# A change to a kernel

A Trainium2 kernel in raw Bass. Each change is traced through the code before it is run; then its result is given, and at the end why.

## The inputs

The reference program's inputs, by name, type and shape:

~~~text
x: float32 [16, 512, 512]
cond_256: float32 [16, 128]
mask_SxS_bk1: bool [512, 512]
L0_cond_Wq: float32 [512, 512]
L0_cond_Wk: float32 [512, 512]
L0_cond_Wv: float32 [512, 512]
L0_cond_Wo: float32 [512, 512]
L0_cond_rms_scale: float32 [512]
L0_cond_Wc: float32 [1024, 128]
L0_cond_bc: float32 [1024]
L0_ffn_rhs: float32 [512, 512]
~~~

## The kernel

This version passes the check below. Parts that the changes do not touch are left out, as marked.

~~~python
import concourse.bass as bass
from concourse import mybir
from contextlib import ExitStack
def adaln_ffn_kernel(nc, x, cond, mask, wq, wk, wv, wo, rms_scale, wc, bc, rhs, out):
    f32, f32r, bf16 = mybir.dt.float32, mybir.dt.float32r, mybir.dt.bfloat16
    u8, i32 = mybir.dt.uint8, mybir.dt.int32
    ALU, ACT, AX = mybir.AluOpType, mybir.ActivationFunctionType, mybir.AxisListType
    P = 128
    B, S, E = x.shape
    C = cond.shape[1]
    H = 16
    D = E // H
    ST, KC = S // P, E // P
    HG = P // D
    SCALE = float(D) ** -0.5
# ... lines 16 to 21 left out
    with ctx:
        def sb(name, shape, dt, scope=ctx):
            return scope.enter_context(nc.sbuf_tensor(name, shape, dt))
        def sem(name):
            return ctx.enter_context(nc.semaphore(name))
        def need(eng, s, value):
# ... lines 28 to 35 stand in the diff
        WT = sb("WT", [P, 4, 2, KC, E], f32r)
        WQ, WK, WV, WO = range(4)
        rhs_q = sb("rhs_q", [P, KC, E], bf16)
        rhs_scale = sb("rhs_scale", [P, E], f32)
        ident = sb("ident", [P, P], f32)
        ident_b = sb("ident_b", [P, P], bf16)
# ... lines 42 to 47 stand in the diff
        meansq = sb("meansq", [P, 2], f32)
        rinv = sb("rinv", [P, 2], f32)
        xm = sb("xm", [P, 2, E], f32)
# ... lines 51 to 53 left out
        yr = sb("yr", [P, E], f32)
# ... lines 55 to 59 left out
        t_wo, t_sq, t_v, t_rinv, t_xm, t_xn = (sem(f"t_{n}") for n in ("wo", "sq", "v", "rinv", "xm", "xn"))
        t_am, t_ls, t_rs, t_y, t_q, t_qtr, t_qT, t_ff, t_z, t_o = (
            sem(f"t_{n}") for n in ("am", "ls", "rs", "y", "q", "qtr", "qT", "ff", "z", "o"))
        t_gs = sem("t_gs")
        t_xr = [sem("t_xr0"), sem("t_xr1")]
        t_st = [sem("t_st0"), sem("t_st1")]
        def hi(m, k):
            return WT[:, m, 0, k, :]
        def lo(m, k):
            return WT[:, m, 1, k, :]
# ... lines 70 to 75 left out
        def tail_wo(pe, b, t, psum):
            last = product3(nc.tensor, psum[:, :], lambda c: O_hi[:, c, t * P:(t + 1) * P],
                            lambda c: O_lo[:, c, t * P:(t + 1) * P],
                            lambda c: hi(WO, c), lambda c: lo(WO, c), KC)
            last.then_inc(t_wo, 1)
        def tail_square(act, b, t, psum):
            act.wait_ge(t_wo, b * ST + t + 1)
            nc.scalar.activation(sq_junk[:, :], psum[:, :], ACT.Square,
                                 accum_out=ssq[:, t % 2:t % 2 + 1]).then_inc(t_sq, 1)
        def tail_rinv(pool, b, t):
            s = slice(t % 2, t % 2 + 1)
            pool.wait_ge(t_v, b * ST + t + 1)
            nc.gpsimd.tensor_tensor(rinv[:, s], meansq[:, s], minus_half[:, :], ALU.pow).then_inc(t_rinv, 1)
        def tail_meansq(dve, b, t):
            s = slice(t % 2, t % 2 + 1)
            dve.wait_ge(t_sq, b * ST + t + 1)
            nc.vector.tensor_scalar(meansq[:, s], ssq[:, s], 1.0 / E, EPS, ALU.mult, ALU.add).then_inc(t_v, 1)
        def tail_gain(dve, b, t, psum, batches_before):
            s = slice(t % 2, t % 2 + 1)
            dve.wait_ge(t_rinv, b * ST + t + 1)
            if t == 0:
                dve.wait_ge(t_gs, b * 16 + 16)
            need(dve, t_st[t % 2], b * 32 + 16 * (t // 2))
            nc.vector.scalar_tensor_tensor(xm[:, t % 2, :], psum[:, :], rinv[:, s], gain_shift[:, 0:E],
                                           ALU.mult, ALU.mult).then_inc(t_xm, 1)
        def tail_shift(pool, b, t):
            pool.wait_ge(t_xm, b * ST + t + 1)
            nc.gpsimd.tensor_tensor(xm[:, t % 2, :], xm[:, t % 2, :], gain_shift[:, E:2 * E],
                                    ALU.add).then_inc(t_xn, 1)
        def tail_scales(dve, b, t):
# ... lines 106 to 115 left out
        def tail_round(act, b, t):
            s = slice(t % 2, t % 2 + 1)
            act.wait_ge(t_rs, b * ST + t + 1)
            need(act, t_q, b * ST + t)
            nc.scalar.activation(yr[:, :], xm[:, t % 2, :], ACT.Identity, bias=rounder[:, :],
                                 scale=row_inv[:, s]).then_inc(t_y, 1)
        def tail_quant(dve, b, t):
            dve.wait_ge(t_y, b * ST + t + 1)
            need(dve, t_qtr, b * ST + t - 1)
            nc.vector.tensor_scalar(q[:, t % 2, :], yr[:, :], ROUND, None, ALU.subtract).then_inc(t_q, 1)
        def tail_q_transpose(pe, b, t, psum):
            pe.wait_ge(t_q, b * ST + t + 1)
            pb = psum[:, 0:E // 2].bitcast(bf16)
            for c in range(KC):
                last = nc.tensor.transpose(pb[:, c * P:(c + 1) * P], q[:, t % 2, c * P:(c + 1) * P], ident_b[:, :])
            last.then_inc(t_qtr, 1)
        def tail_q_copy(dve, b, t, psum):
            dve.wait_ge(t_qtr, b * ST + t + 1)
            need(dve, t_ff, b * ST + t - 1)
            pb = psum[:, 0:E // 2].bitcast(bf16)
            nc.vector.tensor_copy(qT[:, t % 2, :, :].rearrange("p c s -> p (c s)"), pb).then_inc(t_qT, 1)
        def tail_ffn(pe, b, t, psum):
            pe.wait_ge(t_qT, b * ST + t + 1)
            for c in range(KC):
                last = nc.tensor.matmul(psum[:, :], qT[:, t % 2, c, :], rhs_q[:, c, :],
                                        start=(c == 0), stop=(c == KC - 1))
            last.then_inc(t_ff, 1)
        def tail_dequant(dve, b, t, psum):
            dve.wait_ge(t_ff, b * ST + t + 1)
            nc.vector.scalar_tensor_tensor(xm[:, t % 2, :], psum[:, :], row_scale[:, t % 2:t % 2 + 1],
                                           rhs_scale[:, :], ALU.mult, ALU.mult).then_inc(t_z, 1)
        def tail_residual(pool, b, t):
            pool.wait_ge(t_z, b * ST + t + 1)
            pool.wait_ge(t_xr[t % 2], b * 32 + 16 * (t // 2) + 16)
            nc.gpsimd.tensor_tensor(xm[:, t % 2, :], xm[:, t % 2, :], xres[:, t % 2, :],
                                    ALU.add).then_inc(t_o, 1)
        def tail_load_residual(sp, b, t):
            src = x[b, t * P:(t + 1) * P, :]
            need(sp, t_o, b * ST + t - 1)
            stand_alone(sp)
            sp.dma_start(xres[:, t % 2, :], src).then_inc(t_xr[t % 2], 16)
        def tail_store(sp, b, t):
            dst = out[b, t * P:(t + 1) * P, :]
            sp.wait_ge(t_o, b * ST + t + 1)
            stand_alone(sp)
            sp.dma_start(dst, xm[:, t % 2, :]).then_inc(t_st[t % 2], 16)
        def tail_load_gains(sp, b):
            src = mod_rows[b].partition_broadcast(P)
            need(sp, t_xn, b * ST)
            stand_alone(sp)
            sp.dma_start(gain_shift[:, :], src).then_inc(t_gs, 16)
        w_in = [sem(f"w_in{i}") for i in range(5)]
# ... lines 168 to 175 stand in the diff
        flag = sb("flag", [1, 1], i32)
        valid = sb("valid", [P, 1], f32)
# ... lines 178 to 184 stand in the diff
        cond_e = sb("cond_e", [B, C], f32, scope)
        condT = sb("condT", [P, B], f32, scope)
        bc_s = sb("bc_s", [B, 2 * E], f32, scope)
        rms_s = sb("rms_s", [B, E], f32, scope)
        mod_s = sb("mod_s", [B, 2 * E], f32, scope)
        mask_b = sb("mask_b", [P, ST, S], bf16, scope)
        ones_b = sb("ones_b", [P, P], bf16, scope)
        ones_f = sb("ones_f", [P, P], f32, scope)
        r_amax = sb("r_amax", [P, KC], f32, scope)
        r_lscale = sb("r_lscale", [P, KC], f32, scope)
        r_linv = sb("r_linv", [P, KC], f32, scope)
        r_yr = sb("r_yr", [P, KC, E], f32, scope)
        r_qn = sb("r_qn", [P, KC, E], bf16, scope)
        r_dg = sb("r_dg", [P, KC, P], f32, scope)
        left = sb("left", [P, S], f32, scope)
        prod = sb("prod", [P, P], f32, scope)
        sums = sb("sums", [P, 8], f32, scope)
        sel0 = sb("sel0", [P, KC, D], f32, scope)
        weights = [wq, wk, wv, wo, rhs]
        with nc.Block() as block:
            @block.sync
# ... lines 206 to 224 stand in the diff
                    nc.gpsimd.memset(m[:, :], 0.0).then_inc(half_ready, 1)
                pool.wait_ge(half_ready, 2)
# ... lines 227 to 232 stand in the diff
                def linked(s, ins):
                    chain[0] += 1
                    ins.then_inc(s, 1)
                    dve.wait_ge(s, chain[0])
                nc.vector.memset(rounder[:, :], ROUND)
                nc.vector.memset(minus_half[:, :], -0.5)
                nc.vector.memset(ones_f[:, :], 1.0)
                nc.vector.memset(ones_b[:, :], 1.0).then_inc(const_ready, 1)
                nc.vector.memset(sel0[:, :, :], 0.0).then_inc(c_chain, 1)
                dve.wait_ge(c_chain, 1)
# ... lines 243 to 289 stand in the diff
                nc.vector.tensor_scalar(r_lscale[:, :], r_amax[:, :], TINY, 1.0 / QMAX, ALU.max, ALU.mult).then_inc(r_ls, 1)
                dve.wait_ge(r_ls, 1)
                nc.vector.reciprocal(r_linv[:, :], r_lscale[:, :]).then_inc(r_inv, 1)
# ... lines 293 to 367 stand in the diff
            q_mm, q_hi, q_lo = sem("q_mm"), sem("q_hi"), sem("q_lo")
            s_mm, s_mx, m_tr, m_cp = sem("s_mm"), sem("s_mx"), sem("m_tr"), sem("m_cp")
            a_mr = [sem("a_mr0"), sem("a_mr1")]
# ... lines 371 to 392 stand in the diff
            rden = sb("rden", [P, S], f32, fs)
# ... lines 394 to 406 stand in the diff
                return (j, g + 1) if g < 3 else (j + 1, 0)
            def wo_of(j, g):
                return (j - 1, g)
# ... lines 410 to 413 left out
            def tensor(pe):
# ... lines 415 to 417 left out
                        pe.wait_ge(s_mx, b * 8 + 2 * c + p + 1)
                def scores(j, g):
                    if not live(j):
# ... lines 421 to 428 stand in the diff
                        after_max(j, g, p)
                        for r in (2 * p, 2 * p + 1):
                            last = nc.tensor.matmul(bank[r][:, :], ks[0:KROWS, HG * g + r, :],
                                                    qs[0:KROWS, g % 2, r, :], start=True, stop=True)
# ... lines 433 to 441 left out
                def project_out(j, g, psum):
# ... lines 443 to 445 left out
                    if t == 0:
                        pe.wait_ge(n_olo, b * KC + KC)
                    tail_wo(pe, b, t, psum)
                def project_q(j, g, psum):
# ... lines 450 to 452 left out
                    if c == 0:
                        pe.wait_ge(x_lo, b * KC + KC)
# ... lines 455 to 574 left out
                B5, B6, B7 = bank[5:8]
                def step(j):
                    n = j + 1
                    for g in range(ST):
# ... lines 579 to 634 left out
                        if g == 1:
                            ffn(j, g, B7)
                            after_x(n, 0)
                        elif g == 3:
                            after_v(n)
                        project_out(j, g, B6)
# ... lines 641 to 647 stand in the diff
                        return
                    need(act, a_pv, j * KC + g)
                    need(act, a_den, j * KC + g)
                    for p in range(2):
                        act.wait_ge(a_st, j * 8 + 2 * g + p + 1)
                        heads = slice(2 * p, 2 * p + 2)
                        nc.scalar.activation(pr[:, heads, :], four_banks[:, heads, :], ACT.Exp,
                                             scale=SCALE).then_inc(a_ex, 1)
                def copy_maxima(j, g, psum):
# ... lines 657 to 661 left out
                    nc.scalar.activation(mrow[:, :], psum[0:HG, :], ACT.Copy).then_inc(m_cp, 1)
                def q_high(j, g, psum):
# ... lines 664 to 668 left out
                    nc.scalar.activation(qT_hi[:, c % 2, :], psum[:, :], ACT.Copy).then_inc(q_hi, 1)
                def x_high(b, k, psum):
                    if live(b):
                        act.wait_ge(x_tr, b * KC + k + 1)
                        nc.scalar.activation(xT_hi[:, k, :], psum[:, :], ACT.Copy).then_inc(x_hi, 1)
                def keys_high(b, psum):
                    if live(b):
                        act.wait_ge(k_xk, b + 1)
                        nc.scalar.activation(xk_hi[:, :, :].rearrange("p k t -> p (k t)"), psum[:, :],
                                             ACT.Copy).then_inc(k_xkhi, 1)
# ... lines 679 to 712 left out
                def output_high(b, g):
                    if live(b):
                        act.wait_ge(n_of, b * KC + g + 1)
                        if g == 0:
                            need(act, t_wo, b * ST)
                        nc.scalar.activation(O_hi[:, g, :], ou[:, g, :], ACT.Copy).then_inc(n_ohi, 1)
# ... lines 719 to 726 left out
                B5, B6, B7 = bank[5:8]
                def step(j):
                    n = j + 1
                    for g in range(ST):
# ... lines 731 to 759 left out
                        copy_maxima(j, g, B5)
                        square(j, g, B6 if g % 2 else B7)
                        if g == 0:
# ... lines 763 to 769 stand in the diff
                    if live(b):
                        for p in range(2):
                            tiles = slice(2 * p, 2 * p + 2)
                            dve.wait_ge(s_mm, b * 8 + 2 * c + p + 1)
                            nc.vector.reduce_max(mx[:, tiles, 0:HG],
                                                 four_banks[:, tiles, :].rearrange("p t (r k) -> p t r k", k=P),
                                                 AX.X).then_inc(s_mx, 1)
                def q_low(j, g, psum):
                    b, c = q_of(j, g)
                    if live(b):
                        dve.wait_ge(q_hi, b * KC + c + 1)
                        nc.vector.tensor_tensor(qT_lo[:, c % 2, :], psum[:, :], qT_hi[:, c % 2, :].bitcast(f32),
                                                ALU.subtract).then_inc(q_lo, 1)
                def x_low(b, k, psum):
                    if live(b):
                        dve.wait_ge(x_hi, b * KC + k + 1)
                        nc.vector.tensor_tensor(xT_lo[:, k, :], psum[:, :], xT_hi[:, k, :].bitcast(f32),
                                                ALU.subtract).then_inc(x_lo, 1)
                def keys_low(b, psum):
                    if live(b):
                        dve.wait_ge(k_xkhi, b + 1)
                        nc.vector.tensor_tensor(xk_lo[:, :, :].rearrange("p k t -> p (k t)"), psum[:, :],
                                                xk_hi[:, :, :].rearrange("p k t -> p (k t)").bitcast(f32),
                                                ALU.subtract).then_inc(k_xklo, 1)
                def k_low(b, psum):
                    if live(b):
                        dve.wait_ge(k_hi, b + 1)
                        nc.vector.tensor_tensor(kp[:, :, 2 * D:3 * D], psum[:, :].rearrange("p (h d) -> p h d", d=D),
                                                kn[:, :].rearrange("p (h d) -> p h d", d=D).bitcast(f32),
                                                ALU.subtract).then_inc(k_lo, 1)
# ... lines 800 to 814 left out
                def spread(b, g):
                    if live(b):
                        nc.vector.stream_shuffle(rdb[:, g, :], rden[:, :], [g] * 32).then_inc(n_sh, 1)
                def divide(b, g):
                    if live(b):
                        dve.wait_ge(n_sh, b * KC + g + 1)
                        if g == 0:
                            dve.wait_ge(a_ou, b * KC + KC)
                        nc.vector.tensor_tensor(ou[:, g, :], ou[:, g, :], rdb[:, g, :], ALU.mult).then_inc(n_of, 1)
# ... lines 824 to 835 left out
                def quant(j, g):
                    b, t = ffn_of(j, g)
                    if live(b):
                        tail_quant(dve, b, t)
                def q_copy(j, g, psum):
                    b, t = ffn_of(j, g)
                    if live(b):
                        tail_q_copy(dve, b, t, psum)
                def dequant(j, g, psum):
                    b, t = ffn_of(j, g)
# ... lines 846 to 855 stand in the diff
                        if g == 2:
                            x_low(n, 2, B5)
                            x_low(n, 3, B7)
# ... lines 859 to 887 left out
                        if g == 1:
                            x_low(n, 1, B7)
                        gain(j, g, B6 if g % 2 else B7)
                        if g == 0:
                            k_low(n, B6)
                        elif g == 3:
# ... lines 894 to 900 stand in the diff
                        pool.wait_ge(n_ohi, b * KC + g + 1)
                        nc.gpsimd.tensor_tensor(O_lo[:, g, :], ou[:, g, :], O_hi[:, g, :].bitcast(f32),
                                                ALU.subtract).then_inc(n_olo, 1)
                def step(j):
                    for g in range(ST):
# ... lines 906 to 909 left out
                        if live(b):
                            tail_rinv(pool, b, t)
                        if live(b) and g == 3:
                            tail_shift(pool, b, t)
                        b, t = ffn_of(j, g)
                        if live(b):
                            tail_residual(pool, b, t)
# ... lines 917 to 923 stand in the diff
                        src = x[b].rearrange("(t p) e -> p t e", p=P)
                        need(sp, x_tr, b * KC)
                        stand_alone(sp)
                        need(sp, k_xk, b)
                        stand_alone(sp)
                        sp.dma_start(xs[:, :, :], src).then_inc(x_in, 16)
                def send_maxima(j, g):
                    b, c = m_of(j, g)
                    if live(b):
                        sp.wait_ge(m_cp, b * KC + c + 1)
                        sp.dma_start(qs[3 * D:KROWS, c % 2, :, :].bitcast(f32),
                                     mrow[:, :].bitcast(f32)).then_inc(a_mr[c % 2], 16)
                def stack_q(j, g):
# ... lines 937 to 940 left out
                    for r in range(HG):
                        for i, part in enumerate((qT_hi, qT_lo, qT_hi)):
                            sp.dma_start(qs[i * D:(i + 1) * D, c % 2, r, :].bitcast(f32),
                                         part[r * D:(r + 1) * D, c % 2, :].bitcast(f32)).then_inc(a_qs[c % 2], 16)
                def residual(j, g):
                    b, t = ffn_of(j, g)
                    if live(b):
                        tail_load_residual(sp, b, t)
                def store(j, g):
                    b, t = ffn_of(j, g)
                    if live(b):
# ... lines 952 to 959 stand in the diff
                        if g == 0 and live(j - 1):
                            tail_load_gains(sp, j - 1)
# ... lines 962 to 968 stand in the diff
        def general_path():
            g_x, g_go, g_mask, g_mb = sem("g_x"), sem("g_go"), sem("g_mask"), sem("g_mb")
            g_xtr, g_xhi, g_xlo = sem("g_xtr"), sem("g_xhi"), sem("g_xlo")
            g_qk, g_qkc = sem("g_qk"), sem("g_qkc")
# ... lines 973 to 979 stand in the diff
            bias = sb("g_bias", [P, ST, S], f32, gs)
            sm = sb("g_sm", [P, 2, S], f32, gs)
            pr = sb("g_pr", [P, 2, S], f32, gs)
            pT = sb("g_pT", [P, 2, S], f32, gs)
            st4 = sb("g_st4", [P, 2, 4], f32, gs)
# ... lines 985 to 990 stand in the diff
                    sp.wait_ge(g_go, one)
                    stand_alone(sp)
                    sp.dma_start(xs[:, :, :], src).then_inc(g_x, 16)
# ... lines 994 to 1005 left out
                for s in range(2):
                    sp.wait_ge(t_st[s], 16 * B * ST // 2)
# ... lines 1008 to 1013 left out
            def scalar(act):
                with act.Fori(0, B) as b:
                    for k in range(KC):
                        act.wait_ge(g_xtr, b * KC + k + 1)
                        nc.scalar.activation(xT[0][:, k, :], bank[k % 2][:, :], ACT.Copy).then_inc(g_xhi, 1)
# ... lines 1019 to 1022 left out
                    for i in range(UNITS + 3):
                        if i < UNITS:
# ... lines 1025 to 1028 left out
                            nc.scalar.activation(pr[:, s, :], sm[:, s, :], ACT.Exp, bias=st4[:, s, 1:2],
                                                 scale=SCALE, accum_out=st4[:, s, 2:3]).then_inc(g_e, 1)
# ... lines 1031 to 1211 left out
~~~

## The check

Each version is built for the chip and then run in the instruction-level simulator with its race detector on. The run must end, and the outputs must be finite and agree with the reference within bounds. A version can fail by a data race, a semaphore race, a deadlock, NaN or inf, wrong values, a read of memory that it has not written, or a refusal by the build. The simulator fills memory that was never written with NaN and refuses most reads of bytes that still belong to an earlier tile.

## Change 1, to the kernel above

~~~diff
--- before.py
+++ after.py
@@ -28,8 +28,7 @@
             if not isinstance(value, int) or value > 0:
                 eng.wait_ge(s, value)
         def stand_alone(sp):
-            sp.wait_ge(setup_done, 1)
-        setup_done = sem("setup_done")
+            sp.wait_ge(x_in, 16)
         four_banks = ctx.enter_context(nc.psum_tensor("four_banks", [P, 4, 512], f32))
         bank = [four_banks[:, i, :] for i in range(4)] + [
             ctx.enter_context(nc.psum_tensor(f"bank{i}", [P, 512], f32)) for i in range(4, 8)]
@@ -42,6 +41,11 @@
         rounder = sb("rounder", [P, 1], f32)
         minus_half = sb("minus_half", [P, 1], f32)
         mask8 = sb("mask8", [P, ST, S], u8)
+        xs = sb("xs", [P, ST, E], f32)
+        x_in = sem("x_in")
+        kb = sb("kb", [P, KC, HG, P], f32r)
+        ks = sb("ks", [P, H, P], f32r)
+        mx = sb("mx", [P, ST, P], f32)
         gain_shift = sb("gain_shift", [P, 2 * E], f32)
         sq_junk = sb("sq_junk", [P, E], bf16)
         ssq = sb("ssq", [P, 2], f32)
@@ -168,8 +172,8 @@
         w_tr, w_hi, w_lo = sem("w_tr"), sem("w_hi"), sem("w_lo")
         small_in, mask_in, mod_out = sem("small_in"), sem("mask_in"), sem("mod_out")
         const_ready, half_ready = sem("const_ready"), sem("half_ready")
-        r_am, r_ls, r_inv, r_y, r_q, r_qtr, r_done = (sem(f"r_{n}") for n in ("am", "ls", "inv", "y", "q", "qtr", "done"))
-        r_diag, r_bc, r_scale = sem("r_diag"), sem("r_bc"), sem("r_scale")
+        r_tr, r_am, r_ls, r_inv, r_y, r_q, r_qtr = (sem(f"r_{n}") for n in ("tr", "am", "ls", "inv", "y", "q", "qtr"))
+        r_diag, r_bc, r_scale, r_cp = sem("r_diag"), sem("r_bc"), sem("r_scale"), sem("r_cp")
         c_exp, c_chain, c_tr, c_cp = sem("c_exp"), sem("c_chain"), sem("c_tr"), sem("c_cp")
         c_wtr, c_wcp, c_mm, c_mod = sem("c_wtr"), sem("c_wcp"), sem("c_mm"), sem("c_mod")
         m_bf, m_cnt, m_chain, flag_ready = sem("m_bf"), sem("m_cnt"), sem("m_chain"), sem("flag_ready")
@@ -178,7 +182,7 @@
         gather = sb("gather", [P, P], f32)
         valid_sel = sb("valid_sel", [P, KC, D], f32)
         scope = ExitStack()
-        stage = sb("stage", [P, 2, KC, E], f32, scope)
+        stage = sb("stage", [P, 5, KC, E], f32, scope)
         wcs = sb("wcs", [P, 2 * KC, C], f32, scope)
         wcT = sb("wcT", [P, 2 * E], f32, scope)
         cond_s = sb("cond_s", [B, C], f32, scope)
@@ -206,19 +210,19 @@
             def _(sp):
                 def natural(w):
                     return w.rearrange("(c p) n -> p c n", p=P)
-                sp.dma_start(stage[:, 0, :, :], natural(wq)).then_inc(w_in[0], 16)
+                for i in (4, 0):
+                    sp.dma_start(stage[:, i, :, :], natural(weights[i])).then_inc(w_in[i], 16)
+                sp.dma_start(mask8[:, :, :], natural(mask)).then_inc(mask_in, 16)
                 sp.dma_start(stage[:, 1, :, :], natural(wk)).then_inc(w_in[1], 16)
-                sp.dma_start(mask8[:, :, :], natural(mask)).then_inc(mask_in, 16)
                 sp.dma_start(cond_s[:, :], cond).then_inc(small_in, 16)
                 sp.dma_start(wcs[:, :, :], natural(wc)).then_inc(small_in, 16)
                 sp.dma_start(bc_s[:, :], bc.rearrange("(o n) -> o n", o=1).partition_broadcast(B)).then_inc(small_in, 16)
                 sp.dma_start(rms_s[:, :], rms_scale.rearrange("(o n) -> o n", o=1).partition_broadcast(B)).then_inc(small_in, 16)
-                for i in range(2, 5):
-                    sp.wait_ge(w_tr, 4 * (i - 1))
-                    sp.dma_start(stage[:, i % 2, :, :], natural(weights[i])).then_inc(w_in[i], 16)
+                for i in (2, 3):
+                    sp.dma_start(stage[:, i, :, :], natural(weights[i])).then_inc(w_in[i], 16)
+                sp.dma_start(xs[:, :, :], x[0].rearrange("(t p) e -> p t e", p=P)).then_inc(x_in, 16)
                 sp.wait_ge(c_mod, 3)
                 sp.dma_start(mod_rows.rearrange("b o n -> (b o) n"), mod_s[:, :]).then_inc(mod_out, 16)
-                sp.wait_ge(mod_out, 16)
             @block.gpsimd
             def _(pool):
                 for m in (ident, ident_b):
@@ -227,6 +231,8 @@
                 for m in (ident, ident_b):
                     nc.gpsimd.affine_select(out=m[:, :], in_=m[:, :], compare_op=ALU.not_equal, fill=1.0,
                                             base=0, pattern=[[-1, P]], channel_multiplier=1).then_inc(const_ready, 1)
+                pool.wait_ge(const_ready, 3)
+                nc.gpsimd.memset(ks[3 * D:3 * D + 1, :, :].bitcast(f32), -1.0).then_inc(const_ready, 1)
             @block.vector
             def _(dve):
                 chain = [0]
@@ -243,47 +249,10 @@
                 for g in range(KC):
                     nc.vector.memset(sel0[:, g, g:g + 1], 1.0)
                 nc.vector.memset(sel0[:, 0, KC:D], 1.0).then_inc(c_chain, 1)
-                dve.wait_ge(mask_in, 16)
-                nc.vector.tensor_copy(mask_b[:, :, :], mask8[:, :, :]).then_inc(m_bf, 1)
-                dve.wait_ge(c_exp, 1)
-                linked(m_chain, nc.vector.tensor_scalar_add(cond_e[:, :], cond_e[:, :], 1.0))
-                linked(m_chain, nc.vector.reciprocal(cond_e[:, :], cond_e[:, :]))
-                nc.vector.tensor_tensor(cond_s[:, :], cond_s[:, :], cond_e[:, :], ALU.mult).then_inc(c_cp, 1)
-                dve.wait_ge(c_tr, 1)
-                nc.vector.tensor_copy(condT[:, :], bank[4][:, 0:B]).then_inc(c_cp, 1)
-                for h in range(2):
-                    dve.wait_ge(c_wtr, h + 1)
-                    nc.vector.tensor_copy(wcT[:, h * E:(h + 1) * E], bank[5 + h][:, :]).then_inc(c_wcp, 1)
-                dve.wait_ge(c_mm, 2)
-                nc.vector.tensor_tensor(mod_s[:, E:2 * E], bank[5][0:B, :], bc_s[:, 0:E], ALU.add).then_inc(c_mod, 1)
-                nc.vector.tensor_tensor(mod_s[:, 0:E], bank[6][0:B, :], bc_s[:, E:2 * E], ALU.add).then_inc(c_mod, 1)
-                dve.wait_ge(c_mod, 2)
-                nc.vector.scalar_tensor_tensor(mod_s[:, 0:E], mod_s[:, 0:E], 1.0, rms_s[:, :],
-                                               ALU.add, ALU.mult).then_inc(c_mod, 1)
-                dve.wait_ge(m_cnt, 1)
-                last_keys = slice(S - P, S)
-                linked(m_chain, nc.vector.tensor_scalar(left[:, :], bank[7][:, :], -1.0, float(S), ALU.mult, ALU.add))
-                linked(m_chain, nc.vector.tensor_tensor(prod[:, :], bank[7][:, last_keys], left[:, last_keys], ALU.mult))
-                nc.vector.reduce_sum(sums[:, 0:1], left[:, 0:S - P], AX.X)
-                nc.vector.reduce_sum(sums[:, 2:3], left[:, last_keys], AX.X)
-                linked(m_chain, nc.vector.reduce_sum(sums[:, 1:2], prod[:, :], AX.X))
-                nc.vector.tensor_tensor(flag[:, :], sums[0:1, 0:1], sums[0:1, 1:2], ALU.add).then_inc(flag_ready, 1)
-                linked(m_chain, nc.vector.tensor_scalar(sums[:, 3:4], sums[:, 2:3], float(S), None, ALU.max))
-                linked(m_chain, nc.vector.reciprocal(sums[:, 4:5], sums[:, 3:4]))
-                linked(m_chain, nc.vector.tensor_scalar(valid[:, :], bank[4][:, 32:33], -1.0 / S, 1.0, ALU.mult, ALU.add))
-                linked(m_chain, nc.vector.scalar_tensor_tensor(prod[:, :], bank[7][:, last_keys], sums[:, 4:5],
-                                                               ident[:, :], ALU.mult, ALU.add))
-                nc.vector.tensor_scalar(gather[:, :], prod[:, :], valid[:, :], None, ALU.mult)
-                dve.wait_ge(c_chain, 2)
-                nc.vector.tensor_scalar(valid_sel[:, :, :], sel0[:, :, :], valid[:, :], None, ALU.mult)
-                for m in range(4):
-                    for k in range(KC):
-                        u = 4 * m + k
-                        dve.wait_ge(w_hi, u + 1)
-                        nc.vector.tensor_tensor(lo(m, k), bank[u % 4][:, :], hi(m, k).bitcast(f32),
-                                                ALU.subtract).then_inc(w_lo, 1)
+                nc.vector.memset(kb[:, :, :, :].bitcast(f32), 0.0)
+                nc.vector.memset(mx[:, :, :], 0.0)
                 for c in range(KC):
-                    dve.wait_ge(w_tr, 17 + c)
+                    dve.wait_ge(r_tr, c + 1)
                     nc.vector.tensor_reduce(r_amax[:, c:c + 1], bank[c][:, :], AX.X, ALU.max,
                                             apply_absolute_value=True).then_inc(r_am, 1)
                 dve.wait_ge(r_am, KC)
@@ -293,75 +262,131 @@
                 for c in range(KC):
                     last = nc.vector.tensor_scalar(r_dg[:, c, :], ident[:, :], r_lscale[:, c:c + 1], None, ALU.mult)
                 last.then_inc(r_diag, 1)
+                def low_parts(m):
+                    for k in range(KC):
+                        u = KC * m + k
+                        dve.wait_ge(w_hi, u + 1)
+                        nc.vector.tensor_tensor(lo(m, k), bank[4 + k][:, :], hi(m, k).bitcast(f32),
+                                                ALU.subtract).then_inc(w_lo, 1)
+                low_parts(WQ)
                 for c in range(KC):
                     dve.wait_ge(r_y, c + 1)
                     nc.vector.tensor_scalar(r_qn[:, c, :], r_yr[:, c, :], ROUND, None, ALU.subtract).then_inc(r_q, 1)
+                dve.wait_ge(mask_in, 16)
+                nc.vector.tensor_copy(mask_b[:, :, :], mask8[:, :, :]).then_inc(m_bf, 1)
                 dve.wait_ge(r_bc, 1)
-                nc.vector.tensor_copy(rhs_scale[:, :], bank[4][:, :]).then_inc(r_scale, 1)
+                nc.vector.tensor_copy(rhs_scale[:, :], bank[0][:, :]).then_inc(r_scale, 1)
                 for k in range(KC):
                     dve.wait_ge(r_qtr, k + 1)
-                    last = nc.vector.tensor_copy(rhs_q[:, k, :], bank[k][:, 0:E // 2].bitcast(bf16))
-                last.then_inc(setup_done, 1)
+                    nc.vector.tensor_copy(rhs_q[:, k, :],
+                                          bank[(k + 1) % KC][:, 0:E // 2].bitcast(bf16)).then_inc(r_cp, 1)
+                dve.wait_ge(c_exp, 1)
+                linked(m_chain, nc.vector.tensor_scalar_add(cond_e[:, :], cond_e[:, :], 1.0))
+                linked(m_chain, nc.vector.reciprocal(cond_e[:, :], cond_e[:, :]))
+                nc.vector.tensor_tensor(cond_s[:, :], cond_s[:, :], cond_e[:, :], ALU.mult).then_inc(c_cp, 1)
+                low_parts(WK)
+                dve.wait_ge(c_tr, 1)
+                nc.vector.tensor_copy(condT[:, :], bank[1][:, 0:B]).then_inc(c_cp, 1)
+                for h in range(2):
+                    dve.wait_ge(c_wtr, h + 1)
+                    nc.vector.tensor_copy(wcT[:, h * E:(h + 1) * E], bank[2 + h][:, :]).then_inc(c_wcp, 1)
+                dve.wait_ge(m_cnt, 1)
+                last_keys = slice(S - P, S)
+                linked(m_chain, nc.vector.tensor_scalar(left[:, :], bank[0][:, :], -1.0, float(S), ALU.mult, ALU.add))
+                linked(m_chain, nc.vector.tensor_tensor(prod[:, :], bank[0][:, last_keys], left[:, last_keys], ALU.mult))
+                nc.vector.reduce_sum(sums[:, 0:1], left[:, 0:S - P], AX.X)
+                nc.vector.reduce_sum(sums[:, 2:3], left[:, last_keys], AX.X)
+                linked(m_chain, nc.vector.reduce_sum(sums[:, 1:2], prod[:, :], AX.X))
+                nc.vector.tensor_tensor(flag[:, :], sums[0:1, 0:1], sums[0:1, 1:2], ALU.add).then_inc(flag_ready, 1)
+                linked(m_chain, nc.vector.tensor_scalar(sums[:, 3:4], sums[:, 2:3], float(S), None, ALU.max))
+                linked(m_chain, nc.vector.reciprocal(sums[:, 4:5], sums[:, 3:4]))
+                linked(m_chain, nc.vector.tensor_scalar(valid[:, :], bank[1][:, 32:33], -1.0 / S, 1.0, ALU.mult, ALU.add))
+                linked(m_chain, nc.vector.scalar_tensor_tensor(prod[:, :], bank[0][:, last_keys], sums[:, 4:5],
+                                                               ident[:, :], ALU.mult, ALU.add))
+                nc.vector.tensor_scalar(gather[:, :], prod[:, :], valid[:, :], None, ALU.mult)
+                dve.wait_ge(c_chain, 2)
+                nc.vector.tensor_scalar(valid_sel[:, :, :], sel0[:, :, :], valid[:, :], None, ALU.mult)
+                low_parts(WV)
+                dve.wait_ge(c_mm, 2)
+                nc.vector.tensor_tensor(mod_s[:, E:2 * E], bank[2][0:B, :], bc_s[:, 0:E], ALU.add).then_inc(c_mod, 1)
+                nc.vector.tensor_tensor(mod_s[:, 0:E], bank[3][0:B, :], bc_s[:, E:2 * E], ALU.add).then_inc(c_mod, 1)
+                dve.wait_ge(c_mod, 2)
+                nc.vector.scalar_tensor_tensor(mod_s[:, 0:E], mod_s[:, 0:E], 1.0, rms_s[:, :],
+                                               ALU.add, ALU.mult).then_inc(c_mod, 1)
+                low_parts(WO)
             @block.scalar
             def _(act):
-                act.wait_ge(small_in, 64)
-                nc.scalar.activation(cond_e[:, :], cond_s[:, :], ACT.Exp, scale=-1.0).then_inc(c_exp, 1)
-                for m in range(4):
-                    for k in range(KC):
-                        u = 4 * m + k
-                        act.wait_ge(w_tr, u + 1)
-                        nc.scalar.activation(hi(m, k), bank[u % 4][:, :], ACT.Copy).then_inc(w_hi, 1)
+                def high_part(m, k):
+                    act.wait_ge(w_tr, KC * m + k + 1)
+                    nc.scalar.activation(hi(m, k), bank[4 + k][:, :], ACT.Copy).then_inc(w_hi, 1)
+                high_part(WQ, 0)
+                high_part(WQ, 1)
                 act.wait_ge(r_inv, 1)
-                act.wait_ge(const_ready, 3)
                 for c in range(KC):
                     nc.scalar.activation(r_yr[:, c, :], bank[c][:, :], ACT.Identity, bias=rounder[:, :],
                                          scale=r_linv[:, c:c + 1]).then_inc(r_y, 1)
+                high_part(WQ, 2)
+                high_part(WQ, 3)
+                act.wait_ge(small_in, 64)
+                nc.scalar.activation(cond_e[:, :], cond_s[:, :], ACT.Exp, scale=-1.0).then_inc(c_exp, 1)
+                for m in (WK, WV, WO):
+                    for k in range(KC):
+                        high_part(m, k)
             @block.tensor
             def _(pe):
                 pe.wait_ge(const_ready, 3)
+                def transposed(m, k, psum):
+                    for c in range(KC):
+                        last = nc.tensor.transpose(psum[:, c * P:(c + 1) * P],
+                                                   stage[:, m, c, k * P:(k + 1) * P], ident[:, :])
+                    return last
+                def weight(m):
+                    pe.wait_ge(w_in[m], 16)
+                    for k in range(KC):
+                        if m:
+                            pe.wait_ge(w_lo, KC * (m - 1) + k + 1)
+                        transposed(m, k, bank[4 + k]).then_inc(w_tr, 1)
+                pe.wait_ge(w_in[4], 16)
+                for k in range(KC):
+                    transposed(4, k, bank[k]).then_inc(r_tr, 1)
+                weight(WQ)
+                pe.wait_ge(r_diag, 1)
+                pe.wait_ge(r_q, KC)
+                nc.tensor.matmul(bank[0][:, :], ones_f[:, :], r_dg[:, :, :].rearrange("p c n -> p (c n)"),
+                                 start=True, stop=True).then_inc(r_bc, 1)
+                for k in range(KC):
+                    if k == KC - 1:
+                        pe.wait_ge(r_scale, 1)
+                    pb = bank[(k + 1) % KC][:, 0:E // 2].bitcast(bf16)
+                    for c in range(KC):
+                        last = nc.tensor.transpose(pb[:, c * P:(c + 1) * P], r_qn[:, c, k * P:(k + 1) * P], ident_b[:, :])
+                    last.then_inc(r_qtr, 1)
+                weight(WK)
                 pe.wait_ge(m_bf, 1)
+                pe.wait_ge(r_cp, KC)
                 for s in range(ST):
-                    nc.tensor.matmul(bank[7][:, :], ones_b[:, :], mask_b[:, s, :], start=(s == 0), stop=(s == ST - 1))
+                    nc.tensor.matmul(bank[0][:, :], ones_b[:, :], mask_b[:, s, :], start=(s == 0), stop=(s == ST - 1))
                 for s in range(ST):
-                    last = nc.tensor.matmul(bank[4][:, 32:33], mask_b[:, s, S - P:S], ones_b[:, 0:1],
+                    last = nc.tensor.matmul(bank[1][:, 32:33], mask_b[:, s, S - P:S], ones_b[:, 0:1],
                                             start=(s == 0), stop=(s == ST - 1))
                 last.then_inc(m_cnt, 1)
                 pe.wait_ge(c_cp, 1)
-                nc.tensor.transpose(bank[4][:, 0:B], cond_s[:, :], ident[0:B, 0:B]).then_inc(c_tr, 1)
+                nc.tensor.transpose(bank[1][:, 0:B], cond_s[:, :], ident[0:B, 0:B]).then_inc(c_tr, 1)
                 for h in range(2):
                     for c in range(KC):
-                        last = nc.tensor.transpose(bank[5 + h][:, c * P:(c + 1) * P], wcs[:, h * KC + c, :], ident[:, :])
+                        last = nc.tensor.transpose(bank[2 + h][:, c * P:(c + 1) * P], wcs[:, h * KC + c, :], ident[:, :])
                     last.then_inc(c_wtr, 1)
+                weight(WV)
                 pe.wait_ge(c_cp, 2)
                 pe.wait_ge(c_wcp, 2)
                 for h in range(2):
-                    nc.tensor.matmul(bank[5 + h][0:B, :], condT[:, :], wcT[:, h * E:(h + 1) * E],
+                    nc.tensor.matmul(bank[2 + h][0:B, :], condT[:, :], wcT[:, h * E:(h + 1) * E],
                                      start=True, stop=True).then_inc(c_mm, 1)
-                for m in range(5):
-                    pe.wait_ge(w_in[m], 16)
-                    for k in range(KC):
-                        u = 4 * m + k
-                        if u >= 4:
-                            pe.wait_ge(w_lo, u - 3)
-                        for c in range(KC):
-                            last = nc.tensor.transpose(bank[u % 4][:, c * P:(c + 1) * P],
-                                                       stage[:, m % 2, c, k * P:(k + 1) * P], ident[:, :])
-                        last.then_inc(w_tr, 1)
-                pe.wait_ge(r_diag, 1)
-                pe.wait_ge(flag_ready, 1)
-                pe.wait_ge(m_chain, 9)
-                nc.tensor.matmul(bank[4][:, :], ones_f[:, :], r_dg[:, :, :].rearrange("p c n -> p (c n)"),
-                                 start=True, stop=True).then_inc(r_bc, 1)
-                pe.wait_ge(r_q, KC)
-                for k in range(KC):
-                    pb = bank[k][:, 0:E // 2].bitcast(bf16)
-                    for c in range(KC):
-                        last = nc.tensor.transpose(pb[:, c * P:(c + 1) * P], r_qn[:, c, k * P:(k + 1) * P], ident_b[:, :])
-                    last.then_inc(r_qtr, 1)
+                weight(WO)
         scope.close()
         KROWS = 3 * D + 1
         def fast_path():
-            x_in, x_tr, x_hi, x_lo = sem("x_in"), sem("x_tr"), sem("x_hi"), sem("x_lo")
+            x_tr, x_hi, x_lo = sem("x_tr"), sem("x_hi"), sem("x_lo")
             k_xk, k_xkhi, k_xklo, k_mm, k_hi, k_lo, k_kp, k_kt, k_kba, k_kbv, k_st, k_ks = (
                 sem(f"k_{n}") for n in ("xk", "xkhi", "xklo", "mm", "hi", "lo", "kp", "kt", "kba", "kbv", "st", "ks"))
             v_mm, v_cp = sem("v_mm"), sem("v_cp")
@@ -371,22 +396,17 @@
             a_qs = [sem("a_qs0"), sem("a_qs1")]
             a_st, a_ex, a_pv, a_den, a_ou = (sem(f"a_{n}") for n in ("st", "ex", "pv", "den", "ou"))
             n_rec, n_sh, n_of, n_ohi, n_olo = (sem(f"n_{n}") for n in ("rec", "sh", "of", "ohi", "olo"))
-            f_init = sem("f_init")
             fs = ExitStack()
-            xs = sb("xs", [P, ST, E], f32, fs)
             xT_hi = sb("xT_hi", [P, KC, S], f32r, fs)
             xT_lo = sb("xT_lo", [P, KC, S], f32r, fs)
             xk_hi = sb("xk_hi", [P, KC, P], f32r, fs)
             xk_lo = sb("xk_lo", [P, KC, P], f32r, fs)
             kp = sb("kp", [P, H, 3 * D], f32r, fs)
             kn = sb("kn", [P, E], f32r, fs)
-            ks = sb("ks", [P, H, P], f32r, fs)
-            kb = sb("kb", [P, KC, HG, P], f32r, fs)
             v = sb("v", [P, E], f32, fs)
             qT_hi = sb("qT_hi", [P, 2, S], f32r, fs)
             qT_lo = sb("qT_lo", [P, 2, S], f32r, fs)
             qs = sb("qs", [P, 2, HG, S], f32r, fs)
-            mx = sb("mx", [P, ST, P], f32, fs)
             mrow = sb("mrow", [HG, S], f32r, fs)
             pr = sb("pr", [P, HG, S], f32, fs)
             ou = sb("ou", [P, KC, S], f32, fs)
@@ -394,13 +414,14 @@
             rdb = sb("rdb", [P, KC, S], f32, fs)
             def live(b):
                 return not isinstance(b, int) or 0 <= b < B
-            def steps(eng, step):
+            def steps(eng, step, finish):
                 for j in (-1, 0, 1):
                     step(j)
                 with eng.Fori(2, B - 2) as j:
                     step(j)
-                for j in (B - 2, B - 1, B, B + 1):
+                for j in (B - 2, B - 1):
                     step(j)
+                finish(B - 1)
             def q_of(j, g):
                 return (j, g + 2) if g < 2 else (j + 1, g - 2)
             def m_of(j, g):
@@ -421,8 +442,6 @@
                         return
                     if g == 0:
                         pe.wait_ge(k_ks, 2 * j + 2)
-                        if isinstance(j, int) and j == 0:
-                            pe.wait_ge(f_init, 1)
                     pe.wait_ge(a_qs[g % 2], j * 384 + 192 * (g // 2 + 1))
                     pe.wait_ge(a_mr[g % 2], j * 32 + 16 * (g // 2 + 1))
                     for p in range(2):
@@ -641,7 +660,21 @@
                         if g == 1:
                             after_dequant(j, g)
                             x_transposes(n, 1, B7)
-                steps(pe, step)
+                def finish(b):
+                    tail_q_transpose(pe, b - 1, ST - 1, B7)
+                    tail_ffn(pe, b - 1, ST - 1, B7)
+                    pe.wait_ge(n_olo, b * KC + KC)
+                    for t in range(ST):
+                        tail_wo(pe, b, t, bank[t])
+                    pe.wait_ge(m_cp, b * KC + KC)
+                    pe.wait_ge(t_xm, b * ST)
+                    pe.wait_ge(t_z, b * ST)
+                    for t in range(ST):
+                        tail_q_transpose(pe, b, t, B7)
+                        if t >= 2:
+                            pe.wait_ge(t_z, b * ST + t - 1)
+                        tail_ffn(pe, b, t, bank[5 + t % 2])
+                steps(pe, step, finish)
             def scalar(act):
                 def exponentials(j, g):
                     if not live(j):
@@ -763,7 +796,17 @@
                             k_high(n, B6)
                         elif g == 1:
                             x_high(n, 1, B7)
-                steps(act, step)
+                def finish(b):
+                    output_high(b, 0)
+                    tail_round(act, b - 1, ST - 1)
+                    for c in range(1, KC):
+                        output_high(b, c)
+                    for t in range(ST + 1):
+                        if t < ST:
+                            tail_square(act, b, t, bank[t])
+                        if t:
+                            tail_round(act, b, t - 1)
+                steps(act, step, finish)
             def vector(dve):
                 def maxima(j, g):
                     b, c = q_of(j, g)
@@ -846,10 +889,6 @@
                     if live(b):
                         tail_dequant(dve, b, t, psum)
                 B5, B6, B7 = bank[5:8]
-                nc.vector.memset(kb[:, :, :, :].bitcast(f32), 0.0)
-                nc.vector.memset(mx[:, :, :], 0.0)
-                nc.vector.memset(ks[3 * D:KROWS, :, :].bitcast(f32), -1.0).then_inc(f_init, 1)
-                dve.wait_ge(f_init, 1)
                 def step(j):
                     n = j + 1
                     for g in range(ST):
@@ -894,7 +933,29 @@
                             spread(j, 0)
                             divide(j, 0)
                             spread(j, 1)
-                steps(dve, step)
+                def finish(b):
+                    tail_scales(dve, b - 1, ST - 1)
+                    divide(b, 1)
+                    tail_quant(dve, b - 1, ST - 1)
+                    spread(b, 2)
+                    tail_q_copy(dve, b - 1, ST - 1, B7)
+                    divide(b, 2)
+                    spread(b, 3)
+                    divide(b, 3)
+                    tail_dequant(dve, b - 1, ST - 1, B7)
+                    for t in range(ST + 2):
+                        if t < ST:
+                            tail_meansq(dve, b, t)
+                            tail_gain(dve, b, t, bank[t], 0)
+                        if t >= 1 and t <= ST:
+                            tail_q_copy(dve, b, t - 1, B7)
+                        if t < ST:
+                            tail_scales(dve, b, t)
+                        if t >= 1 and t <= ST:
+                            tail_dequant(dve, b, t - 1, bank[5 + (t - 1) % 2])
+                        if t < ST:
+                            tail_quant(dve, b, t)
+                steps(dve, step, finish)
             def gpsimd(pool):
                 def output_low(b, g):
                     if live(b):
@@ -917,7 +978,17 @@
                         b, t = wo_of(j, g)
                         if live(b) and g != 3:
                             tail_shift(pool, b, t)
-                steps(pool, step)
+                def finish(b):
+                    for c in range(KC):
+                        output_low(b, c)
+                    tail_residual(pool, b - 1, ST - 1)
+                    for t in range(ST + 1):
+                        if t < ST:
+                            tail_rinv(pool, b, t)
+                            tail_shift(pool, b, t)
+                        if t:
+                            tail_residual(pool, b, t - 1)
+                steps(pool, step, finish)
             def sync(sp):
                 def load_x(b):
                     if live(b):
@@ -952,8 +1023,6 @@
                         tail_store(sp, b, t)
                 def step(j):
                     for g in range(ST):
-                        if isinstance(j, int) and j == -1 and g == 0:
-                            load_x(0)
                         if g == 2:
                             load_x(j + 2)
                         residual(j, g)
@@ -962,7 +1031,17 @@
                         send_maxima(j, g)
                         stack_q(j, g)
                         store(j, g)
-                steps(sp, step)
+                def finish(b):
+                    tail_load_residual(sp, b - 1, ST - 1)
+                    tail_load_gains(sp, b)
+                    tail_load_residual(sp, b, 0)
+                    tail_store(sp, b - 1, ST - 1)
+                    for t in range(ST):
+                        if t + 1 < ST:
+                            tail_load_residual(sp, b, t + 1)
+                        tail_store(sp, b, t)
+                sp.wait_ge(mod_out, 16)
+                steps(sp, step, finish)
                 for s in range(2):
                     sp.wait_ge(t_st[s], 16 * B * ST // 2)
             return fs, sync, gpsimd, scalar, vector, tensor
@@ -973,7 +1052,6 @@
             g_s, g_sm, g_mx, g_nb, g_e, g_rl, g_pn, g_tr, g_pt, g_pv, g_ohi, g_olo = (
                 sem(f"g_{n}") for n in ("s", "sm", "mx", "nb", "e", "rl", "pn", "tr", "pt", "pv", "ohi", "olo"))
             gs = ExitStack()
-            xs = sb("g_xs", [P, ST, E], f32, gs)
             xT = [sb(f"g_xT{i}", [P, KC, S], f32r, gs) for i in range(2)]
             qk = sb("g_qkT", [P, 2, KC, S], f32, gs)
             v = sb("g_v", [P, ST, E], f32, gs)
@@ -985,6 +1063,8 @@
             UNITS = H * ST
             units = [(n // (HG * ST), n // ST % HG, n % ST) for n in range(UNITS)]
             def sync(sp):
+                sp.wait_ge(mod_out, 16)
+                sp.wait_ge(x_in, 16)
                 with sp.Fori(0, B) as b:
                     src = x[b].rearrange("(t p) e -> p t e", p=P)
                     one = b + 1
~~~

### Trace

1. Hunks, in order.
- `stand_alone` waits on `x_in` 16; `setup_done` goes.
- `xs`, `x_in`, `kb`, `ks`, `mx` move to the outer scope.
- Setup semaphores gain `r_tr`, `r_cp`.
- `stage` grows from 2 to 5 slots.
- The sync block loads five weights and x[0]; its last `mod_out` wait goes.
- gpsimd sets row 3*D of `ks`.
- Vector, scalar and tensor setup is reordered: rhs, mask and cond in banks 0-3, weights in banks 4-7.
- The fast path drops `f_init` and the four buffers and adds `finish` per engine. Both paths wait `mod_out` on sync only.

2. Space. Widths give E = S = 512, ST = KC = HG = 4, D = 32, C = 128. `stage` grows by 24 KiB, and 26 KiB moves outward: `xs` 8, `kb` 8, `ks` 8, `mx` 2. Fast-path total is unchanged. The old fast scope is 108 KiB; the new setup scope is about 81 KiB plus the 26 moved, 107. Setup therefore peaks no higher than the fast path of the passing kernel. No refusal for space follows.

3. gpsimd. `const_ready` reaches 3 from `ones_b` and two `affine_select`s; the pool waits for 3 before the fourth increment, so waits for 3 stay unambiguous. Row 96 is a quadrant start, SBUF, one row: legal. Who orders it before the scores matmul, now that `f_init` is gone? Nobody waits for 4. Only the end of the `nc.Block()` could join the engines; its code is not printed.

4. Setup banks. Banks 0-3 hold rhs. `r_bc` overwrites bank 0 after `r_q` 4, which follows all `r_y` and `r_am`. Transposes for k=0,1,2 use banks 1,2,3; k=3 uses bank 0 after `r_scale`. Mask counts reuse bank 0 after `r_cp` 4. `cond` enters bank 1 columns 0:B beside column 32, and the vector engine reads both after `c_tr`. Banks 2-3 are rewritten for `c_mm` after `c_wcp` 2. Each reuse has a wait.

5. Setup for a cycle. scalar: WQ 0, 1, then `r_inv`, `r_y`, WQ 2, 3. vector: `r_inv` comes before `low_parts(WQ)`, which needs `w_hi` 3 and 4, after `r_y`. tensor issues all of WQ with no `w_lo` wait. Next, `weight(WK)` needs `w_lo` 1-4, done. `m_bf` precedes `r_bc` on the vector queue. scalar waits `small_in` 64 before WK, and those loads depend on nothing. Forward progress holds. `rounder` is covered for scalar by `r_inv`, which the same vector queue raises later.

6. `stand_alone`. The first x load raises `x_in` to 16; the next load on sync waits `x_tr` 4, so it cannot contribute to that first 16. The later trivial waits pass.

7. `finish`, b = B-1. tensor: banks 0-3 are free after `n_olo`, since that follows `a_ou`. B7 at t is rewritten after `t_qT` of t-1. `bank[5 + t % 2]` at t=2 waits `t_z` b*4+1, i.e. dequant 0, which the vector queue does in iteration 1. `tail_gain` at t=2 needs the store of t=0, reached through pool residual 0, in pool iteration 1. sync loads residual (b-1,3), gains, residual (b,0), then stores: each `need` is met by pool work already queued. `ssq` slot 0 is rewritten by square 2 after round 0, hence after meansq 0. No deadlock appears.

8. The moved wait: `sp.wait_ge(mod_out, 16)` was in the setup block; now the DMA `mod_rows... <- mod_s` may be in flight when setup ends. `mod_s` belongs to `scope`, closed before the fast buffers are allocated. Which buffer takes its bytes? From the common base: `stage` 40960, `wcs` to 45056, `wcT` to 49152, `cond_s` and `cond_e` to 50176, `condT` 4B more, `bc_s` to 54272+4B, `rms_s` to 56320+4B, so `mod_s` spans 56320+4B to 60416+4B. New fast buffers: `xT_hi`, `xT_lo` to 16384, `xk_*` to 20480, `kp` to 26624, `kn` 28672, `v` 30720, `qT_*` 38912, `qs` 55296, `mrow` 55296-57344, `pr` 57344-65536. `mrow` (partitions 0-3) and `pr` overlap `mod_s` for any moderate B, if frees are reused in stack order.

9. Is the write ordered after that DMA read? `pr` needs scores, which wait `a_mr`, a DMA sync issues after `mod_out`: ordered. `mrow` is written by `copy_maxima`: first trip j=-1, g=3, batch 0, c=0. Its printed chain is x (already loaded) → `x_hi`/`x_lo` → q and `kb` → `s_mm` → `s_mx` → `m_tr` → `m_cp`. No printed link comes from sync after `mod_out`; `stack_q` and `send_maxima` come later in the data flow. The head of `copy_maxima` is left out, and a first-trip need on `a_mr` would be zero.

10. Could a block-end join close it? It would join engine queues, and sync may leave once the DMA is issued. The Trainium skill's DMA page says the ordering an author has is the completion semaphore; only sync waits on it here. In time the DMA very probably ends during `weight(WO)`, so only a detector of missing order reports it.

11. Without such a join things are worse. PE writes banks 5-7 for x while `low_parts(WO)` may still read banks 4-7; formerly `setup_done` ahead of the x load ordered this. Now x is loaded in setup and `x_in` says nothing about the vector engine. The skill's PSUM page says two engines on the same bank and quadrant collide.

12. Weighing: steps 8-9 leave an unordered reuse of `mod_s` bytes by `mrow`, and steps 3 and 11 leave `ks` and banks 4-7 to an unprinted block end. Counts, values and space otherwise hold. A data race is the forecast, with passing possible if block end also retires the DMA or the detector goes by time.

Verdict before the run: it fails with a data race (chance of passing: 42 in 100).

### Result

The version failed with a data race.

~~~text
RaceCondition: Single-core race (core 0)
WRITE(mrow) without proper synchronization with prior op READ(mod_s) that updates mod_out to 16, but this WRITE only waited on mod_out >= 0. The prior op is SDMA packets on HWDGE queue of SP (qSPDynamicHW) engines 0,1,2,3,4,5,6,7,8,9,10,11,12,13,14,15 (#11 on engine 0).
Prior Instruction I-64 :  SP DMACopy wait:S[c_mod]>=3 out=[dt.float32@mod_rows_set:[[1024, 16], [1, 1024]]] in=[dt.float32@mod_s_set:[[1024, 16], [1, 1024]]] queue=qSPDynamicHW mode=Copy oob_is_err=True cce_op=AluOpType.bypass single_packet=False ant_dge_precooked=True  update:S[mod_out]+=16
Current Instruction I-1313 : ACT Activation wait:S[m_tr]>=1 out=[dt.float32r@mrow_set:[[512, 4], [1, 512]]] in=[dt.float32@bank5_set:[[512, 4], [1, 512]], 0, 1, 0] func=ActivationFunctionType.Copy  update:S[m_cp]++1
~~~

## Trying a fix

Steps 8 and 9 found this: I-64 reads `mod_s` and raises `mod_out` to 16, while I-1313 writes `mrow` after `m_tr` 1 alone. The ACT queue needs `mod_out` 16 before its first `mrow` copy; waiting there leaves setup free to end earlier.

~~~diff
--- before.py
+++ after.py
@@ -693,4 +693,6 @@
                     act.wait_ge(m_tr, b * KC + c + 1)
                     need(act, a_mr[(c + 1) % 2], b * 32 + 16 * ((c + 1) // 2))
+                    if isinstance(j, int) and j == -1:
+                        act.wait_ge(mod_out, 16)
                     nc.scalar.activation(mrow[:, :], psum[0:HG, :], ACT.Copy).then_inc(m_cp, 1)
                 def q_high(j, g, psum):
~~~

The first live copy comes at `j` = -1, `g` = 3, so the wait stands before every `mrow` write; `pr`, the other overlapping buffer, is written later on the same queue. Nothing behind the wait feeds the DMA, whose issue needs only `c_mod` 3, so no cycle arises. No space or count changes. The risk is a second fault in `finish`, which the first run may not have reached; its printed bank and slot waits hold when recounted. Chance of passing: 78 in 100.

The patched version failed with a data race.

~~~text
RaceCondition: Single-core race (core 0)
WRITE(sq_junk) without proper synchronization with prior op WRITE(sq_junk) which is Activation instruction #734, but this WRITE is only synchronized with Activation instructions through #733.
Prior Instruction I-1909 : ACT Activation wait:S[t_wo]>=61 out=[dt.bfloat16@sq_junk_set:[[512, 128], [1, 512]], dt.float32@ssq_set:[[2, 128], [1, 1]]] in=[dt.float32@four_banks_set:[[2048, 128], [1, 512]], 0, 1, 0] func=ActivationFunctionType.Square  update:S[t_sq]++1
Current Instruction I-1911 : ACT Activation wait:S[t_wo]>=62 out=[dt.bfloat16@sq_junk_set:[[512, 128], [1, 512]], dt.float32@ssq_set+1:[[2, 128], [1, 1]]] in=[dt.float32@four_banks_set+512:[[2048, 128], [1, 512]], 0, 1, 0] func=ActivationFunctionType.Square  update:S[t_sq]++1
~~~

### A second try, on top of the first

The `mrow` race is gone; another that it hid now shows, in the scalar `finish`. I-1909 waits `t_wo` 61, so it is `tail_square` for t = 0; I-1911, waiting 62, is t = 1. Both write `sq_junk`. At t = 0 no `tail_round` follows, so nothing tells ACT that the first write has ended. The loop added by the change set this off. The same slip recurs: `tail_round` for t - 2 stands between later squares, but its `t_rs` count is raised by `tail_scales`, which the vector queue runs before `tail_meansq` of t - 1, so square t - 1 stays uncovered. A repair must supply square t - 1's own completion, `t_sq` at `b * ST + t`, before square t. Waiting in the loop covers every t and leaves the steady steps unchanged.

~~~diff
--- before.py
+++ after.py
@@ -806,4 +806,5 @@
                     for t in range(ST + 1):
                         if t < ST:
+                            act.wait_ge(t_sq, b * ST + t)
                             tail_square(act, b, t, bank[t])
                         if t:
~~~

Before square t exactly `b * ST + t` squares have been issued, all earlier on ACT, so each wait is met by work already queued and cannot deadlock; it orders every `sq_junk` pair in the loop. Space and increments stay as they were. The `finish` queues reuse `yr`, `q`, `qT`, `xm`, `meansq` and `rinv` behind printed waits. What remains is a fault in left-out lines such as `tail_scales`, or one later in the tail, so passing is likely but not sure. Chance of passing: 82 in 100.

The patched version passed the check.

The pass confirms both waits together; the second was never run alone, and the patched version was not run on a chip. It supplies both orders, giving up overlap of the first `mrow` copy with the DMA and of successive squares. No printed line reads `sq_junk`, and squares t - 1 and t use different `ssq` slots, so no printed result hangs on the second order: that wait meets the checker's rule. At t = 0 the `t_sq` wait repeats an order that `tail_round` likely gave. "A repair must supply" goes too far: `t_v` at that count, raised after `t_sq`, would also serve. That `tail_scales` raises `t_rs` rests on left-out lines.

## Why change 1 failed

An engine can take a DMA's data accesses as over once its full semaphore count has arrived, and no smaller count shows it; that is the rule of the Trainium skill's DMA page. Before the change, `sp.wait_ge(mod_out, 16)` was the setup block's last sync instruction, so that block did not end on sync with the read of `mod_s` in flight.

The second fault has its own rule: for the checker, issue order on ACT does not end an earlier write. A wait that rests on that instruction's completion, directly or through a chain, or an explicit drain must stand between the two writes. The old drain steps kept one g per pass, with other ACT work and its waits between squares, which likely gave that chain.

No printed wait gives a chip an order for the first pair either. Whether the DMA has ended there when `mrow` is written was not measured.

The trace in hindsight. The forecast was right for the first fault. Steps 8 and 9 decided it, and with B = 16 the spans and the first trip (j = -1, g = 3, batch 0) agree. Step 7 followed `ssq` through scalar's `finish` and not `sq_junk`, so it missed the second fault. Step 9 rested on the left-out head of `copy_maxima`; the first message shows that it supplied no order. Step 10's "very probably ends during `weight(WO)`" is a guess that no run tested. The fault of steps 3 and 11 over `ks` and banks 4-7 was conditional. The patched version keeps the printed lines for both and passes, so for the checker they are ordered, likely by the block end.

To carry over. When a DMA's completion wait is moved past the end of a scope, check which new buffers take its source or destination bytes and whether each first writer, on any engine, is ordered after that semaphore. When a loop is rewritten, check scratch outputs too: for the checker, two writes of the same bytes on an engine such as ACT still need a completion between them. The accumulating matmuls printed here run without one.
